# A change to a kernel

A Trainium2 kernel in raw Bass. Each change is traced through the code before it is run; then its result is given, and at the end why.

## The inputs

From the reference program:

~~~python
kernel_name = 'mk_xattn_ffn_d1_seqx_r8_0a059a'
~~~

The reference program's inputs, by name, type and shape:

~~~text
x: float32 [4, 256, 256]
ctx_1024: float32 [4, 256, 128]
L0_xattn_in_proj_w: float32 [256, 128]
L0_xattn_conv_w: float32 [256, 4]
L0_xattn_conv_b: float32 [256]
L0_xattn_x_proj_w: float32 [40, 256]
L0_xattn_dt_proj_w: float32 [256, 8]
L0_xattn_dt_proj_b: float32 [256]
L0_xattn_A_log: float32 [256, 16]
L0_xattn_D: float32 [256]
L0_ffn_Wg: float32 [256, 8]
L0_ffn_w1: float32 [8, 256, 1024]
L0_ffn_w2: float32 [8, 1024, 256]
~~~

## The kernel

This version passes the check below. Parts that the changes do not touch are left out, as marked.

~~~python
from contextlib import ExitStack
import numpy as np
import concourse.bass as bass
from concourse import mybir
F32 = mybir.dt.float32
F32R = mybir.dt.float32r
BF16 = mybir.dt.bfloat16
U32 = mybir.dt.uint32
ALU = mybir.AluOpType
ACT = mybir.ActivationFunctionType
AX = mybir.AxisListType
P = 128
B, L, DM = 4, 256, 256
DC = 128
DI, DS, TAPS, DR = 256, 16, 4, 8
EC = DI // P
T = B * L
TILES = T // P
BT = L // P
NE, TOPK, DFF = 8, 2, 1024
CAP = (5 * T * TOPK // NE + 3) // 4
SLOTS = NE * CAP
# ... lines 23 to 25 left out
KC = DM // P
ROW = DM + 2
DROPPED = 8192.0
EPS = 1e-5
CB, DSK, CONVW, ALOG = 0, 1, 2, 2 + TAPS
# ... lines 31 to 44 stand in the diff
W1_LATER = 4
EXP_SET = "natural_log_exp_and_others"
YBANK, CBANK, BBANK, WBANK, DABANK = 0, 1, 2, 3, 4
V0BANK = DABANK + 3
def cols(b):
    return slice(b * L, (b + 1) * L)
def tiles_of(b):
    return slice(b * BT, (b + 1) * BT)
def build(nc, x, ctx_t, inproj_t, xproj_t, dt_small, conv_w, chan, wg, w1, w2, consts, slot_numbers, sel,
          out):
    xe_dram = nc.dram_tensor("expert_rows", [SLOTS, ROW], F32, kind="Internal").ap()
    b_dram = nc.dram_tensor("b_rows", [B, DS, L], F32, kind="Internal").ap()
    with ExitStack() as ctx:
        def alloc(stack, name, shape, dt=F32):
            return stack.enter_context(nc.sbuf_tensor(name, shape, dt))
        def sb(name, shape, dt=F32):
            return alloc(ctx, name, shape, dt)
        cst = sb("cst", [P, NCONST])
# ... lines 63 to 65 left out
        wgs = sb("wgs", [P, KC, NE])
        w1raw = sb("w1raw", [P, KC, DFF])
# ... lines 68 to 72 left out
        tri = sb("tri", [P, P], BF16)
        ones = sb("ones", [P, P], BF16)
        onesf = sb("onesf", [P, P])
        fill = sb("fill", [P, ROW])
# ... lines 77 to 81 left out
        rz = sb("rz", [P, TILES])
        nmz = sb("nmz", [P, TILES])
# ... lines 84 to 100 stand in the diff
        gates = sb("gates", [P, NE * ET, 1])
        dst = sb("dst", [P, NE * ET, 1], U32)
# ... lines 103 to 108 left out
        def sm(name, shape, dt=F32):
            return alloc(scan_mem, name, shape, dt)
# ... lines 111 to 116 left out
        ctxs = sm("ctxs", [DC, T])
        xps = sm("xps", [P, EC, XPC])
# ... lines 119 to 128 stand in the diff
        h = [sm(f"h{i}", [P, EC, 2, L]) for i in range(HRING)]
        hc = [sm(f"hc{i}", [P, EC, 2, L]) for i in range(SUMS)]
# ... lines 131 to 144 left out
        ps = ctx.enter_context(nc.psum_tensor("ps", [P, 8, 2 * L], F32))
        y = ps[:, YBANK, :].rearrange("p (t e) -> p t e", e=DI)
        def by_chunk(bank):
            return ps[:, bank, :].rearrange("p (c t) -> p c t", c=EC)
# ... lines 149 to 162 stand in the diff
        @block.sync
        def _(sp):
# ... lines 165 to 194 stand in the diff
            spread_b(3)
            x1_to_out(1)
            sp.wait_ge(s["delta_done"], EC * B)
            sp.dma_start(w1raw[:], w1[0]).then_inc(s["w1_in"], 16)
# ... lines 199 to 232 left out
        def _(pool):
# ... lines 234 to 251 left out
            pool.wait_ge(s["fill_made"], 1)
            z_rstd(1, tiles_of(0))
            nc.gpsimd.tensor_copy(tri[:], cst[:, CTRI:CTRI + P])
# ... lines 255 to 269 stand in the diff
                ).then_inc(s["dbu_done"], 1)
            def softplus_d(b):
                pool.wait_ge(s["sp_exp"], b + 1)
                nc.gpsimd.tensor_scalar(spd, spe, 1.0, -1.0, ALU.add, ALU.add).then_inc(s["sp_d"], 1)
            def softplus(b):
                pool.wait_ge(s["sp_t"], b + 1)
                pool.wait_ge(s["sp_d"], b + 1)
                nc.gpsimd.tensor_tensor(spt, spt, spd, ALU.subtract).then_inc(s["sp_w"], 1)
                pool.wait_ge(s["sp_ln"], b + 1)
                pool.wait_ge(s["sp_w"], b + 1)
                nc.gpsimd.tensor_tensor(delta[:, :, cols(b)], spl, spt, ALU.add).then_inc(s["delta_done"], EC)
            def delta_u(b):
                pool.wait_ge(s["delta_done"], EC * (b + 1))
                nc.gpsimd.tensor_tensor(du[:, :, cols(b)], delta[:, :, cols(b)], u[:, :, cols(b)], ALU.mult
                                        ).then_inc(s["du_done"], 1)
# ... lines 285 to 292 left out
            def send(b):
                pool.wait_ge(s["gates_done"], b + 1)
                pool.wait_ge(s["slots_done"], b + 1)
                for j in range(b * BT, (b + 1) * BT):
                    pool.wait_ge(s["xn_done"], j + 1)
                    for k in range(TOPK):
                        nc.gpsimd.indirect_dma_start(
                            xe_dram, bass.IndirectOffsetOnAxis(ap=sloti[:, j, k:k + 1], axis=0),
                            xrow[:, j, k, :], None, bounds_check=SLOTS - 1, oob_is_err=False
                        ).then_inc(s["scattered1" if b == B - 1 else "scattered0"], 16)
            for j in range(1, STEPS):
                b, p = divmod(j - DRING, PAIRS)
# ... lines 305 to 327 stand in the diff
            pool.wait_ge(s["xe_in"], 32)
            send(B - 1)
            def low_w2(e, m):
                fs = slice(m * FP, (m + 1) * FP)
                pool.wait_ge(s["w2hi_done"], WP * e + m + 1)
# ... lines 333 to 363 left out
        def _(act):
# ... lines 365 to 369 left out
            def z_silu(tiles, scaled):
                act.wait_ge(s["z_scale"], scaled)
                for j in tiles:
                    ins = nc.scalar.activation(zs[:, j, :], xnat[:, j, :], ACT.Silu,
                                               bias=nmz[:, j:j + 1], scale=rz[:, j:j + 1])
                ins.then_inc(s["zs_done"], 1)
            def u_silu(b, bank):
                act.wait_ge(s["conv_psum"], b)
# ... lines 378 to 390 stand in the diff
                    act.wait_ge(s["delta_done"], EC * b)
                nc.scalar.activation(spe, by_chunk(bank), ACT.Abs).then_inc(s["sp_abs"], 1)
                act.wait_ge(s["sp_abs"], b + 1)
                nc.scalar.activation(spe, spe, ACT.Exp, scale=-1.0).then_inc(s["sp_exp"], 1)
            def logs(b):
                act.wait_ge(s["sp_exp"], b + 1)
                nc.scalar.activation(spl, spe, ACT.Ln, bias=1.0).then_inc(s["sp_ln"], 1)
# ... lines 398 to 401 left out
            def b_copy(j):
                act.wait_ge(s["b_psum"], j + 1)
                nc.scalar.activation(bsb[0][:, 2 * j:2 * j + 2, :], by_chunk(BBANK), ACT.Copy
                                     ).then_inc(s["b_done"], 1)
# ... lines 406 to 417 left out
            def x1_turned(b):
                act.wait_ge(s["xt_psum"], b + 1)
# ... lines 420 to 451 stand in the diff
            act.wait_ge(s["ch_in"], 16)
            for c in range(EC):
                act.wait_ge(s["cv_done"], c + 1)
                nc.scalar.activation(u[:, c, cols(0)], conv0[:, c, :], ACT.Silu, bias=ch[:, c, CB:CB + 1]
# ... lines 456 to 509 stand in the diff
                fs = slice(m * FP, (m + 1) * FP)
                act.wait_ge(s["w2_in"], 16 * (e + 1))
                act.wait_ge(s["o_psum"], e)
                nc.scalar.activation(w2hi[:, fs, :], w2raw[:, fs, :], ACT.Copy).then_inc(s["w2hi_done"], 1)
            def rows_hi(e):
                act.wait_ge(s["xet_psum"], e + KC)
# ... lines 516 to 546 left out
        def _(pe):
            pe.wait_ge(s["fill_made"], 1)
            def keep_clock(n, bank):
                for _ in range(n):
                    nc.tensor.matmul(ps[:, bank, 0:P], onesf[:], onesf[:], start=True, stop=True)
            def x_proj(b, c, bank):
                return nc.tensor.matmul(ps[0:XPC, bank, 0:L], xps[:, c, :], u[:, c, cols(b)],
                                        start=(c == 0), stop=(c == EC - 1))
            def dt_bias(bank):
                for c in range(EC):
                    nc.tensor.matmul(by_chunk(bank)[:, c, :], dts[0:1, 2 * DI + c * P:2 * DI + (c + 1) * P],
                                     onesf[0:1, 0:1].to_broadcast([1, L]), start=(c == 0), stop=False,
                                     skip_group_check=True)
            def dt_part(b, k, bank):
                for c in range(EC):
                    ins = nc.tensor.matmul(by_chunk(bank)[:, c, :], wdt[:, k, c * P:(c + 1) * P],
                                           u[:, k, cols(b)], start=False, stop=(k == EC - 1),
                                           skip_group_check=True)
                return ins
# ... lines 566 to 573 left out
            def z_turn(b):
                for n in range(2 * BT):
                    j, c = 2 * b + n // 2, n % 2
                    ins = nc.tensor.transpose(
                        ps[:, WBANK, n * P:(n + 1) * P],
                        zs[:, 2 * b + c, (j % 2) * P:(j % 2 + 1) * P], ident)
# ... lines 580 to 586 stand in the diff
                if j:
                    pe.wait_ge(s["b_done"], j)
                cast(BBANK, 2 * j, 0).then_inc(s["b_psum"], 1)
            def c_cast(g):
                b, p = divmod(g, PAIRS)
                pe.wait_ge(s["stack_done"], b + 1)
                if g:
                    pe.wait_ge(s["mult_done"], g)
                cast(CBANK, DS + 2 * p, b).then_inc(s["c_psum"], 1)
# ... lines 596 to 610 left out
            def turn_x1(b):
                pe.wait_ge(s["x1_done"], b + 1)
                for c in range(KC):
                    for t in range(BT):
                        ins = nc.tensor.transpose(
                            ps[:, BBANK, (2 * c + t) * P:(2 * c + t + 1) * P],
                            x1[:, b * BT + t, c * P:(c + 1) * P], ident)
                ins.then_inc(s["xt_psum"], 1)
            def logits(b):
                pe.wait_ge(s["wg_done"], 1)
                pe.wait_ge(s["xt_done"], b + 1)
                for t in range(BT):
                    for c in range(KC):
                        ins = nc.tensor.matmul(ps[:, BBANK, t * NE:(t + 1) * NE],
                                               xnt[:, c, t * P:(t + 1) * P], wgs[:, c, :],
                                               start=(t == 0 and c == 0), stop=(c == KC - 1),
# ... lines 627 to 645 stand in the diff
                nc.tensor.matmul(ps[:, bank, 0:L], inps[:, c * P:(c + 1) * P], ctxs[:, cols(0)],
                                 start=True, stop=True).then_inc(s["xe0_psum"], 1)
            pe.wait_ge(s["dts_in"], 16)
            for k in range(EC):
                ins = nc.tensor.matmul(ps[:, YBANK, k * DI:(k + 1) * DI], dts[:, DI + k * P:DI + (k + 1) * P],
# ... lines 651 to 682 stand in the diff
                    c_cast(g + 1)
                if p == 0:
                    if b == 0:
                        pe.wait_ge(s["a_done"], 1)
                        pe.wait_ge(s["u_done"], 2 * EC)
                    else:
# ... lines 689 to 720 stand in the diff
                if b + 2 < B and p in (6, 7):
# ... lines 722 to 738 stand in the diff
                    nc.tensor.matmul(ps[:, 6 + c, t * P:t * P + EROWS[t]],
# ... lines 740 to 756 stand in the diff
                nc.tensor.matmul(out_, hi_a, lo_b, start=False, stop=False)
                return nc.tensor.matmul(out_, lo_a, hi_b, start=False, stop=stop)
            def turn_rows(e):
                pe.wait_ge(s["xe_in"], 32 * (e + 1))
# ... lines 761 to 843 left out
        def _(dve):
            linked = [0]
            def link(ins):
                linked[0] += 1
                ins.then_inc(s["dve_step"], 1)
                dve.wait_ge(s["dve_step"], linked[0])
# ... lines 850 to 852 left out
            def z_stats(tiles):
# ... lines 854 to 856 left out
            def z_variance(tiles, ins):
# ... lines 858 to 862 left out
                nc.vector.tensor_scalar(vz[:, ts], mvz[:, ts, 1], EPS, None, ALU.add).then_inc(s["z_stats"], 1)
            def z_scales(n, tiles):
# ... lines 865 to 880 stand in the diff
                if b:
                    dve.wait_ge(s["delta_done"], EC * b)
                nc.vector.scalar_tensor_tensor(out=spt, in0=by_chunk(bank), scalar=0.0, in1=spe,
                                               op0=ALU.max, op1=ALU.add).then_inc(s["sp_t"], 1)
# ... lines 885 to 887 left out
            for k in range(TAPS):
                for c, bank in ((0, WBANK), (1, CBANK)):
# ... lines 890 to 892 left out
                    else:
                        dve.wait_ge(s["cv_step"], EC * (k - 1) + c + 1)
                        ins = nc.vector.scalar_tensor_tensor(
                            out=conv0[:, c, k:L], in0=ps[:, bank, 0:L - k], scalar=tap, in1=conv0[:, c, k:L],
                            op0=ALU.mult, op1=ALU.add)
# ... lines 898 to 913 stand in the diff
            dve.wait_ge(s["sp_w"], 1)
            dve.wait_ge(s["sp_ln"], 1)
            for c in range(EC):
                nc.vector.tensor_tensor(delta[:, c, cols(0)], spl[:, c, :], spt[:, c, :], ALU.add
                                        ).then_inc(s["delta_done"], 1)
# ... lines 919 to 959 left out
            def variance(b, ins):
# ... lines 961 to 965 left out
                nc.vector.tensor_scalar(vx[:, tiles], mvx[:, tiles, 1], EPS, None, ALU.add
                                        ).then_inc(s["ln_var"], 1)
# ... lines 968 to 1022 stand in the diff
                if g + 1 < STEPS:
                    scan(g + 1)
                mult(g)
# ... lines 1026 to 1033 stand in the diff
                        dve.wait_ge(s["x_in"], 16)
                    if p in (1, 2, 3):
                        ins = z_stats(range(2 * p, 2 * p + 2))
                    if p == 3:
                        z_variance(range(BT, TILES), ins)
# ... lines 1039 to 1052 stand in the diff
            dve.wait_ge(s["gate_done"], B)
# ... lines 1054 to 1059 stand in the diff
                if first:
                    dve.wait_ge(s["meta_in"], 32)
                else:
                    dve.wait_ge(s["xe_in"], 32 * (e + 1))
# ... lines 1064 to 1108 left out
            link(nc.vector.tensor_tensor(key[:], slot[:, tiles, 0], slot[:, tiles, 1], ALU.min))
            dve.wait_ge(s["numbers_in"], 16)
            for t in range(BT):
                nc.vector.tensor_scalar(takes[:, t, :], numbers[:], key[:, t:t + 1], None, ALU.is_equal
                                        ).then_inc(s["takes_done"], 1)
            for m in range(WP):
                low_w1(0, m)
            for c in range(KC):
                dve.wait_ge(s["xthi_done"], c + 1)
                nc.vector.tensor_tensor(xtlo[:, c, 0:CAP], ps[:, 6 + c, 0:CAP], xthi[:, c, 0:CAP].bitcast(F32),
                                        ALU.subtract).then_inc(s["xtlo_done"], 1)
# ... lines 1120 to 1122 left out
            expert(NE - 1, False, True)
            gated_rows(NE - 1)
# ... lines 1125 to 1131 stand in the diff
        a = np.asarray(a)
        return a.reshape(a.shape[0] // P, P, -1).transpose(1, 0, 2)
    x_proj = np.asarray(L0_xattn_x_proj_w).T
    chan = np.concatenate([np.asarray(a).reshape(DI, -1) for a in (
        L0_xattn_conv_b, L0_xattn_D, L0_xattn_conv_w, L0_xattn_A_log)], axis=1)
# ... lines 1137 to 1140 left out
    consts = np.zeros((P, NCONST), np.float32)
    consts[:, CID:CID + P] = np.eye(P)
    consts[:, CTRI:CTRI + P] = np.triu(np.ones((P, P)), 1)
# ... lines 1144 to 1157 stand in the diff
        "wg": by_chunk(L0_ffn_Wg),
        "w1": np.asarray(L0_ffn_w1).reshape(NE, KC, P, DFF).transpose(0, 2, 1, 3),
# ... lines 1160 to 1166 stand in the diff
    for name, a in arrays.items():
        a = np.ascontiguousarray(a)
        feed["in_" + name] = a
        ins[name] = nc.dram_tensor("in_" + name, a.shape, mybir.dt.from_np(a.dtype), kind="ExternalInput").ap()
# ... lines 1171 to 1174 left out
~~~

## The check

Each version is built for the chip and then run in the instruction-level simulator with its race detector on. The run must end, and the outputs must be finite and agree with the reference within bounds. A version can fail by a data race, a semaphore race, a deadlock, NaN or inf, wrong values, a read of memory that it has not written, or a refusal by the build. The simulator fills memory that was never written with NaN and refuses most reads of bytes that still belong to an earlier tile.

## Change 1, to the kernel above

~~~diff
--- before.py
+++ after.py
@@ -31,14 +31,17 @@
 NCH = ALOG + DS
 CID, CTRI, CDST = 0, P, 2 * P
 CIOTA = CDST + TILES
-NCONST = CIOTA + NE
+CBASE = CIOTA + NE
+CEND = CBASE + BT * NE
+NCONST = CEND + BT * NE
 BC = 2 * DS
-XPC = 3 * BC
+XPC = 2 * BC
 WP = 4
 FP = FC // WP
 PAIRS = DS // 2
 STEPS = B * PAIRS
 DRING = 4
+CASTS = 2
 HRING = 3
 SUMS = 2
 SLOTS_DA = 2
@@ -84,17 +87,15 @@
         vx = sb("vx", [P, TILES])
         rx = sb("rx", [P, TILES])
         nmx = sb("nmx", [P, TILES])
-        lg = sb("lg", [P, TILES, NE])
         top = sb("top", [P, TILES, NE])
         etop = sb("etop", [P, TILES, NE])
         topi = sb("topi", [P, TILES, NE], U32)
-        topf = sb("topf", [P, TILES, TOPK])
         rsum = sb("rsum", [P, TILES])
-        oh = sb("oh", [P, TILES, TOPK, NE])
+        oh = sb("oh", [P, TILES, TOPK, NE], BF16)
         ohc = sb("ohc", [P, TILES, TOPK, NE])
-        cum = sb("cum", [P, BT, NE])
-        multi = sb("multi", [P, TILES, NE], BF16)
-        pos = sb("pos", [P, TILES, TOPK])
+        over = sb("over", [P, BT, NE])
+        place_of = sb("place_of", [P, BT, NE])
+        ntop = sb("ntop", [P, TILES])
         slot = sb("slot", [P, TILES, TOPK])
         key = sb("key", [P, BT])
         sloti = sb("sloti", [P, TILES, TOPK], U32)
@@ -119,10 +120,9 @@
         u = sm("u", [P, EC, T])
         delta = sm("delta", [P, EC, T])
         du = sm("du", [P, EC, T])
-        sels = sm("sels", [XPC, BC * P], BF16)
-        stack = sm("stack", [XPC, T], BF16)
-        rest = sm("rest", [XPC, L])
-        brow = sm("brow", [DS, L])
+        sels = sm("sels", [XPC, BC], F32R)
+        stack = sm("stack", [XPC, T], F32R)
+        brow = sm("brow", [XPC, L])
         xnt = sm("xnt", [P, KC, BT * P])
         bsb = [sm(f"bsb{i}", [P, DS, L]) for i in range(2)]
         dbu = [sm(f"dbu{i}", [P, EC, 2, L]) for i in range(DRING)]
@@ -149,14 +149,14 @@
         def decays(r):
             return ps[:, DABANK + 2 * r:DABANK + 2 * r + 2, :]
         s = {n: ctx.enter_context(nc.semaphore(n)) for n in (
-            "ctx_in0 ctx_in inp_in dts_in xps_in x_in0 x_in small_in sel_in w1_in w2_in xe_in fill_made xe_filled "
+            "ctx_in0 ctx_in inp_in dts_in xps_in x_in0 x_in small_in sel_in sel_done w1_in w2_in xe_in fill_made xe_filled "
             "cw_in ch_in cw_done a_done const_done xe0_psum wdt_psum wdt_done cv_step cv_done conv_psum u_done "
             "xp_psum hi_done brow_done brow_out b_lo_in b_hi_in stack_done v_psum "
             "sp_abs sp_exp sp_ln sp_d sp_t sp_w delta_done du_done a_exp a_neg "
             "z_stats z_rstd z_scale zs_done zt_psum zt_done wg_psum wg_done "
             "b_psum b_done c_psum da_done scan_done dbu_done first_dbu mult_done ysum_done "
-            "gate_done x1_done ln_var ln_rstd ln_scale xn_done xt_psum xt_done lg_psum lg_done top_sub top_exp "
-            "multi_done pos_psum pos_done gates_done slots_done scattered0 scattered1 takes_done numbers_in meta_in "
+            "gate_done x1_done ln_var ln_rstd ln_scale xn_done xt_psum xt_done lg_psum top_bias top_exp "
+            "oh_done pos_psum gates_done slots_done scattered0 scattered1 takes_done numbers_in meta_in "
             "w1hi_done w1lo_done w2hi_done w2lo_done xet_psum xthi_done xtlo_done meta_done "
             "h_psum hthi_done htlo_done o_psum o_done r_psum so_far_set so_far_in0 so_far_in1 so_far_in2 r_done res_out x1_out dve_step").split()}
         block = ctx.enter_context(nc.Block())
@@ -165,30 +165,29 @@
             sp.dma_start(ctxs[:, cols(0)], ctx_t[:, cols(0)]).then_inc(s["ctx_in0"], 16)
             sp.dma_start(xps[:], xproj_t).then_inc(s["xps_in"], 16)
             sp.dma_start(xnat[:, tiles_of(0), :], x[:, tiles_of(0), :]).then_inc(s["x_in0"], 16)
-            sp.dma_start(sels[:], sel).then_inc(s["sel_in"], 16)
+            sp.dma_start(brow[0:XPC, 0:BC], sel).then_inc(s["sel_in"], 16)
             sp.dma_start(cst[:], consts).then_inc(s["small_in"], 16)
             sp.dma_start(wgs[:], wg).then_inc(s["small_in"], 16)
             sp.dma_start(ctxs[:, L:T], ctx_t[:, L:T]).then_inc(s["ctx_in"], 16)
             sp.dma_start(xnat[:, BT:TILES, :], x[:, BT:TILES, :]).then_inc(s["x_in"], 16)
             sp.dma_start(numbers[:], slot_numbers).then_inc(s["numbers_in"], 16)
-            sp.wait_ge(s["fill_made"], 1)
-            sp.wait_ge(s["delta_done"], EC)
-            sp.dma_start(xe_dram.rearrange("(t p) r -> p t r", p=P),
-                         fill[:, None, :].to_broadcast([P, SLOTS // P, ROW])).then_inc(s["xe_filled"], 16)
             def spread_b(b):
-                sp.wait_ge(s["brow_done"], b)
-                sp.dma_start(b_dram[b], brow[:]).then_inc(s["brow_out"], 16)
-                sp.wait_ge(s["brow_out"], 16 * b)
+                sp.wait_ge(s["brow_done"], b + 1)
+                sp.dma_start(b_dram[b], brow[0:DS, :]).then_inc(s["brow_out"], 16)
+                sp.wait_ge(s["brow_out"], 16 * (b + 1))
                 if b >= 2:
                     sp.wait_ge(s["dbu_done"], PAIRS * (b - 1) - 1)
-                for name, n0 in (("b_lo_in", 0), ("b_hi_in", PAIRS)):
-                    ns = slice(n0, n0 + PAIRS)
-                    sp.dma_start(bsb[b % 2][:, ns, :], b_dram[b:b + 1, ns, :].to_broadcast([P, PAIRS, L])
+                for name, n0, n1 in (("b_lo_in", 0 if b else 2 * CASTS, PAIRS), ("b_hi_in", PAIRS, DS)):
+                    sp.dma_start(bsb[b % 2][:, n0:n1, :], b_dram[b:b + 1, n0:n1, :].to_broadcast([P, n1 - n0, L])
                                  ).then_inc(s[name], 16)
             def x1_to_out(b):
                 sp.wait_ge(s["x1_done"], b + 1)
                 sp.dma_start(out[cols(b)].rearrange("(t p) d -> p t d", p=P), x1[:, tiles_of(b), :]
                              ).then_inc(s["x1_out"], 16)
+            spread_b(0)
+            sp.wait_ge(s["fill_made"], 1)
+            sp.dma_start(xe_dram.rearrange("(t p) r -> p t r", p=P),
+                         fill[:, None, :].to_broadcast([P, SLOTS // P, ROW])).then_inc(s["xe_filled"], 16)
             spread_b(1)
             spread_b(2)
             x1_to_out(0)
@@ -255,15 +254,31 @@
             for j in range(TILES):
                 ins = nc.gpsimd.tensor_copy(xrow[:, j, :, DM + 1], cst[:, CDST + j:CDST + j + 1].to_broadcast([P, TOPK]))
             ins.then_inc(s["const_done"], 1)
+            def quiet(g):
+                b, p = divmod(g, PAIRS)
+                pool.wait_ge(s["mult_done"], g + 1)
+                if b == 0 and p == 3:
+                    pool.wait_ge(s["z_stats"], 2)
+                if b == 0 and p == 6:
+                    pool.wait_ge(s["z_scale"], 2)
+                if b >= 1:
+                    if p == (1 if b == B - 1 else 2):
+                        pool.wait_ge(s["ln_var"], b)
+                    if p == (3 if b == B - 1 else 5):
+                        pool.wait_ge(s["ln_scale"], b)
+                    if p == (4 if b == B - 1 else 6):
+                        pool.wait_ge(s["gates_done"], b)
             def drive(j):
                 b, p = divmod(j, PAIRS)
                 pool.wait_ge(s["du_done"], b + 1)
-                if b == 0:
+                if j < CASTS:
                     pool.wait_ge(s["b_done"], j + 1)
                 else:
-                    pool.wait_ge(s["b_lo_in" if p < PAIRS // 2 else "b_hi_in"], 16 * b)
-                if j >= DRING:
-                    pool.wait_ge(s["scan_done"], SLOTS_DA + j - DRING + 1)
+                    pool.wait_ge(s["b_lo_in" if p < PAIRS // 2 else "b_hi_in"], 16 * (b + 1))
+                if j == DRING:
+                    pool.wait_ge(s["scan_done"], SLOTS_DA + 1)
+                if j > DRING:
+                    quiet(j - DRING - 1)
                 nc.gpsimd.tensor_tensor(
                     dbu[j % DRING][:], du[:, :, None, cols(b)].to_broadcast([P, EC, 2, L]),
                     bsb[b % 2][:, None, 2 * p:2 * p + 2, :].to_broadcast([P, EC, 2, L]), ALU.mult
@@ -305,23 +320,19 @@
                 if b == 0:
                     if p == 3:
                         z_rstd(2, slice(BT, TILES))
-                    if p == 4:
-                        softplus_d(1)
-                        softplus(1)
-                        delta_u(1)
+                if b >= 0 and b + 1 < B and p == 3:
+                    softplus_d(b + 1)
+                    softplus(b + 1)
+                    delta_u(b + 1)
                 if b >= 1:
                     if p == 0:
                         add_x(b - 1)
                     if p == 2:
                         row_rstd(b - 1)
-                    if p == 3 and b + 1 < B:
-                        softplus_d(b + 1)
-                        softplus(b + 1)
-                        delta_u(b + 1)
-                    if p == 1 and b >= 2:
-                        if b == 2:
+                    if p == 7:
+                        if b == 1:
                             pool.wait_ge(s["xe_filled"], 16)
-                        send(b - 2)
+                        send(b - 1)
                 drive(j)
             send(B - 2)
             row_rstd(B - 1)
@@ -378,13 +389,13 @@
                 for c in range(EC):
                     nc.scalar.activation(u[:, c, cols(b)], by_chunk(bank)[:, c, :], ACT.Silu,
                                          bias=ch[:, c, CB:CB + 1]).then_inc(s["u_done"], 1)
-            def hi_rows(b, bank):
+            def hi_rows(b):
                 act.wait_ge(s["xp_psum"], b + 1)
-                nc.scalar.activation(stack[:, cols(b)], ps[0:XPC, bank, 0:L], ACT.Copy).then_inc(s["hi_done"], 1)
-            def b_rows(b, bank):
-                if b >= 2:
-                    act.wait_ge(s["brow_out"], 16 * (b - 1))
-                nc.scalar.activation(brow[:], ps[0:DS, bank, 0:L], ACT.Copy).then_inc(s["brow_done"], 1)
+                nc.scalar.activation(stack[:, cols(b)], ps[0:XPC, BBANK, 0:L], ACT.Copy).then_inc(s["hi_done"], 1)
+            def b_rows(b):
+                if b:
+                    act.wait_ge(s["brow_out"], 16 * b)
+                nc.scalar.activation(brow[0:DS, :], ps[0:DS, BBANK, 0:L], ACT.Copy).then_inc(s["brow_done"], 1)
             def decay_exps(b, bank):
                 act.wait_ge(s["v_psum"], b + 1)
                 if b:
@@ -420,32 +431,25 @@
                 if b:
                     act.wait_ge(s["lg_psum"], b)
                 nc.scalar.activation(xnt[:], by_chunk(BBANK), ACT.Copy).then_inc(s["xt_done"], 1)
-            def logits_out(b):
-                act.wait_ge(s["lg_psum"], b + 1)
-                nc.scalar.activation(lg[:, tiles_of(b), :],
-                                     ps[:, BBANK, 0:BT * NE].rearrange("p (t e) -> p t e", e=NE),
-                                     ACT.Copy).then_inc(s["lg_done"], 1)
-            def counts_out(b):
-                act.wait_ge(s["pos_psum"], b + 1)
-                if b:
-                    act.wait_ge(s["slots_done"], b)
-                nc.scalar.activation(cum[:], ps[:, BBANK, 0:BT * NE].rearrange("p (t e) -> p t e", e=NE),
-                                     ACT.Copy).then_inc(s["pos_done"], 1)
             def normalise(j):
                 act.wait_ge(s["ln_scale"], j // BT + 1)
                 nc.scalar.activation(xrow[:, j, :, 0:DM],
                                      x1[:, j:j + 1, :].to_broadcast([P, TOPK, DM]), ACT.Identity,
                                      bias=nmx[:, j:j + 1], scale=rx[:, j:j + 1]).then_inc(s["xn_done"], 1)
             def top_exp(b):
-                act.wait_ge(s["top_sub"], b + 1)
-                nc.scalar.activation(etop[:, tiles_of(b), :], etop[:, tiles_of(b), :], ACT.Exp
-                                     ).then_inc(s["top_exp"], 1)
+                act.wait_ge(s["top_bias"], b + 1)
+                for j in range(b * BT, (b + 1) * BT):
+                    ins = nc.scalar.activation(etop[:, j, :], top[:, j, :], ACT.Exp, bias=ntop[:, j:j + 1],
+                                               scale=rx[:, j:j + 1])
+                ins.then_inc(s["top_exp"], 1)
             def split_w1(e, m):
                 fs = slice(m * FP * P, (m + 1) * FP * P)
                 act.wait_ge(s["w1_in"], 16 * (e + 1))
                 act.wait_ge(s["h_psum"], FC * e)
                 nc.scalar.activation(w1hi[:, :, fs], w1raw[:, :, fs], ACT.Copy
                                      ).then_inc(s["w1hi_done"], 1)
+            act.wait_ge(s["sel_in"], 16)
+            nc.scalar.activation(sels[:], brow[0:XPC, 0:BC], ACT.Copy).then_inc(s["sel_done"], 1)
             act.wait_ge(s["wdt_psum"], 1)
             nc.scalar.activation(wdt[:], ps[:, YBANK, :].rearrange("p (k d) -> p k d", k=EC), ACT.Copy
                                  ).then_inc(s["wdt_done"], 1)
@@ -456,54 +460,45 @@
                                      ).then_inc(s["u_done"], 1)
             nc.scalar.preload_act_table_set(EXP_SET)
             nc.scalar.activation(anegs[:], ch[:, :, ALOG:ALOG + DS], ACT.Exp).then_inc(s["a_exp"], 1)
-            hi_rows(0, BBANK)
             decay_exps(0, V0BANK)
+            hi_rows(0)
+            act.wait_ge(s["sel_done"], 1)
+            b_rows(0)
+            logs(0)
             b_copy(0)
-            logs(0)
             b_copy(1)
             act.wait_ge(s["a_neg"], 1)
             decay(0)
             decay(1)
-            b_copy(2)
             for g in range(STEPS):
                 b, p = divmod(g, PAIRS)
                 if g + 2 < STEPS:
                     decay(g + 2)
-                if g + 3 < PAIRS:
-                    b_copy(g + 3)
                 nb = b + 1
                 if nb < B:
-                    bank = WBANK if b == 0 else BBANK
                     if p == 0:
                         nc.scalar.preload_act_table(ACT.Silu)
                         u_silu(nb, YBANK if b == 0 else WBANK)
                         z_silu(range(2 * b, TILES if b == 2 else 2 * b + 2), 1 if b == 0 else 2)
                         nc.scalar.preload_act_table_set(EXP_SET)
                     if p == 2:
-                        hi_rows(nb, bank)
-                        b_rows(nb, bank)
-                    if p == (4 if b == 0 else 2):
+                        hi_rows(nb)
+                        b_rows(nb)
                         decay_exps(nb, WBANK)
                         logs(nb)
                 if p == 6:
                     z_turned(b)
                 if b >= 1:
-                    early = 1 if b == B - 1 else 0
-                    if p == 4 - early:
+                    if p == (2 if b == B - 1 else 4):
                         x1_turned(b - 1)
-                    if p == 5 - early:
-                        logits_out(b - 1)
-                    if p == 7 - early:
+                    if p == (4 if b == B - 1 else 6):
                         top_exp(b - 1)
-                        counts_out(b - 1)
                         for j in range((b - 1) * BT, b * BT):
                             normalise(j)
             for m in range(WP):
                 split_w1(0, m)
             x1_turned(B - 1)
-            logits_out(B - 1)
             top_exp(B - 1)
-            counts_out(B - 1)
             for j in range((B - 1) * BT, TILES):
                 normalise(j)
             def split_w2(e, m):
@@ -580,7 +575,8 @@
                 ins.then_inc(s["zt_psum"], 1)
             def cast(bank, n0, b):
                 for i in range(2):
-                    ins = nc.tensor.matmul(ps[:, bank, i * L:(i + 1) * L], sels[:, (n0 + i) * P:(n0 + i + 1) * P],
+                    n = n0 + i
+                    ins = nc.tensor.matmul(ps[:, bank, i * L:(i + 1) * L], sels[:, n:n + 1].to_broadcast([XPC, P]),
                                            stack[:, cols(b)], start=(i == 0), stop=True, skip_group_check=True)
                 return ins
             def b_cast(j):
@@ -627,19 +623,21 @@
                                                skip_group_check=True)
                 ins.then_inc(s["lg_psum"], 1)
             def counts(b):
-                pe.wait_ge(s["multi_done"], b + 1)
-                pe.wait_ge(s["lg_done"], b + 1)
+                pe.wait_ge(s["oh_done"], b + 1)
                 before = ps[:, BBANK, 0:BT * NE].rearrange("p (t e) -> p t e", e=NE)
-                mb = multi[:, tiles_of(b), :]
-                last = nc.tensor.matmul(before, tri[:], mb, start=True, stop=False, skip_group_check=True)
-                for t in range(1, BT):
-                    last = nc.tensor.matmul(before[:, t:BT, :], ones[:], mb[:, 0:BT - t, :],
-                                            start=False, stop=False, skip_group_check=True)
-                for j in range(b * BT):
-                    last = nc.tensor.matmul(before, ones[:], multi[:, j:j + 1, :].to_broadcast([P, BT, NE]),
-                                            start=False, stop=False, skip_group_check=True)
+                nc.tensor.matmul(before, onesf[0:1, :], cst[0:1, CBASE:CBASE + BT * NE].rearrange("p (t e) -> p t e", e=NE),
+                                 start=True, stop=False, skip_group_check=True)
+                for k in range(TOPK):
+                    last = nc.tensor.matmul(before, tri[:], oh[:, tiles_of(b), k, :], start=False, stop=False,
+                                            skip_group_check=True)
+                    for t in range(1, BT):
+                        last = nc.tensor.matmul(before[:, t:BT, :], ones[:], oh[:, b * BT:(b + 1) * BT - t, k, :],
+                                                start=False, stop=False, skip_group_check=True)
+                    for j in range(b * BT):
+                        last = nc.tensor.matmul(before, ones[:], oh[:, j:j + 1, k, :].to_broadcast([P, BT, NE]),
+                                                start=False, stop=False, skip_group_check=True)
                 last.then_inc(s["pos_psum"], 1)
-            keep_clock(11, V0BANK)
+            keep_clock(5, V0BANK)
             pe.wait_ge(s["inp_in"], 16)
             pe.wait_ge(s["ctx_in0"], 16)
             for c, bank in ((0, WBANK), (1, CBANK)):
@@ -651,32 +649,34 @@
                                        dts[:, 0:DI], start=(k == 0), stop=True, skip_group_check=True)
             ins.then_inc(s["wdt_psum"], 1)
             dt_bias(V0BANK)
+            keep_clock(7, BBANK)
+            pe.wait_ge(s["wdt_done"], 1)
+            for k in range(EC):
+                pe.wait_ge(s["u_done"], k + 1)
+                ins = dt_part(0, k, V0BANK)
+            ins.then_inc(s["v_psum"], 1)
+            def project(b):
+                for c in range(EC):
+                    ins = x_proj(b, c, BBANK)
+                ins.then_inc(s["xp_psum"], 1)
             pe.wait_ge(s["xps_in"], 16)
-            pe.wait_ge(s["wdt_done"], 1)
-            for c in range(EC):
-                pe.wait_ge(s["u_done"], c + 1)
-                ins = x_proj(0, c, BBANK)
-                if c == EC - 1:
-                    ins.then_inc(s["xp_psum"], 1)
-                ins = dt_part(0, c, V0BANK)
-            ins.then_inc(s["v_psum"], 1)
+            project(0)
             pe.wait_ge(s["small_in"], 32)
             for c in range(KC):
                 ins = nc.tensor.matmul(ps[:, CBANK, 0:NE], onesf[:], wgs[:, c, :], start=(c == 0),
                                        stop=(c == KC - 1))
             ins.then_inc(s["wg_psum"], 1)
-            pe.wait_ge(s["sel_in"], 16)
+            pe.wait_ge(s["sel_done"], 1)
             pe.wait_ge(s["stack_done"], 1)
+            pe.wait_ge(s["brow_done"], 1)
             b_cast(0)
-            pe.wait_ge(s["wg_done"], 1)
-            c_cast(0)
             b_cast(1)
             pe.wait_ge(s["ctx_in"], 16)
             pe.wait_ge(s["cw_done"], 1)
             conv(1, 0, YBANK)
-            b_cast(2)
+            pe.wait_ge(s["wg_done"], 1)
+            c_cast(0)
             conv(1, 1, YBANK)
-            b_cast(3)
             for g in range(STEPS):
                 b, p = divmod(g, PAIRS)
                 if g + 1 < STEPS:
@@ -689,32 +689,21 @@
                         pe.wait_ge(s["gate_done"], b)
                     open_sums(b)
                 add_state(g, range(BT)).then_inc(s["ysum_done"], 1)
-                if g + 4 < PAIRS:
-                    b_cast(g + 4)
                 nb = b + 1
-                if nb < B:
-                    if p == 1:
-                        pe.wait_ge(s["u_done"], EC * (nb + 1))
-                        bank = WBANK if b == 0 else BBANK
-                        if b == 1:
-                            pe.wait_ge(s["b_done"], PAIRS)
-                        if b == 2:
-                            pe.wait_ge(s["pos_done"], 1)
-                        for c in range(EC):
-                            ins = x_proj(nb, c, bank)
-                        ins.then_inc(s["xp_psum"], 1)
-                    if p == (3 if b == 0 else 1):
-                        if b == 0:
-                            pe.wait_ge(s["stack_done"], 2)
-                            pe.wait_ge(s["brow_done"], 1)
-                        dt_bias(WBANK)
-                        dt_part(nb, 0, WBANK)
-                        dt_part(nb, 1, WBANK).then_inc(s["v_psum"], 1)
+                if nb < B and p == 1:
+                    pe.wait_ge(s["u_done"], EC * (nb + 1))
+                    if b < 2:
+                        pe.wait_ge(s["b_done"], CASTS)
+                    else:
+                        pe.wait_ge(s["slots_done"], b - 1)
+                    project(nb)
+                    dt_bias(WBANK)
+                    dt_part(nb, 0, WBANK)
+                    dt_part(nb, 1, WBANK).then_inc(s["v_psum"], 1)
                 if p == 5:
                     pe.wait_ge(s["zs_done"], min(b + 1, B - 1))
                     if nb < B:
                         pe.wait_ge(s["sp_t"], nb + 1)
-                        pe.wait_ge(s["sp_abs"], nb + 1)
                     else:
                         pe.wait_ge(s["zt_done"], b)
                     z_turn(b)
@@ -722,17 +711,16 @@
                     pe.wait_ge(s["zt_done"], b + 1)
                     conv(b + 2, p - 6, WBANK)
                 if b >= 1:
-                    early = 1 if b == B - 1 else 0
-                    if p == 3 - early:
+                    if p == (1 if b == B - 1 else 3):
                         if nb < B:
                             pe.wait_ge(s["stack_done"], nb + 1)
-                            pe.wait_ge(s["brow_done"], nb)
+                            pe.wait_ge(s["brow_done"], nb + 1)
                         else:
-                            pe.wait_ge(s["pos_done"], b - 1)
+                            pe.wait_ge(s["slots_done"], b - 1)
                         turn_x1(b - 1)
-                    if p == 4 - early:
+                    if p == (2 if b == B - 1 else 4):
                         logits(b - 1)
-                    if p == 6 - early:
+                    if p == (3 if b == B - 1 else 5):
                         counts(b - 1)
             def place_rows(c):
                 for t in range(ET):
@@ -740,17 +728,17 @@
                                      xe[0:EROWS[t], t, c * P:(c + 1) * P],
                                      cst[0:EROWS[t], CID:CID + EROWS[t]], start=(t == 0), stop=False,
                                      skip_group_check=True)
+            pe.wait_ge(s["slots_done"], B - 1)
             pe.wait_ge(s["scan_done"], SLOTS_DA + STEPS)
+            keep_clock(4, DABANK)
+            turn_x1(B - 1)
+            keep_clock(4, DABANK)
+            logits(B - 1)
             pe.wait_ge(s["xe_in"], 32)
             place_rows(0)
-            pe.wait_ge(s["pos_done"], B - 1)
-            turn_x1(B - 1)
+            counts(B - 1)
             place_rows(1)
-            logits(B - 1)
-            keep_clock(8, CBANK)
-            counts(B - 1)
-            keep_clock(8, CBANK)
-            pe.wait_ge(s["pos_done"], B)
+            pe.wait_ge(s["slots_done"], B)
             pe.wait_ge(s["zt_done"], B)
             def split_mm(out_, hi_a, lo_a, hi_b, lo_b, start, stop):
                 nc.tensor.matmul(out_, hi_a, hi_b, start=start, stop=False)
@@ -865,16 +853,11 @@
                 dve.wait_ge(s["z_rstd"], n)
                 nc.vector.scalar_tensor_tensor(out=nmz[:, tiles], in0=mvz[:, tiles, 0], scalar=-1.0, in1=rz[:, tiles],
                                                op0=ALU.mult, op1=ALU.mult).then_inc(s["z_scale"], 1)
-            def parts(b, bank):
-                bs = cols(b)
+            def lo_rows(b):
                 dve.wait_ge(s["hi_done"], b + 1)
-                if b:
-                    dve.wait_ge(s["brow_done"], b)
-                link(nc.vector.tensor_tensor(rest[:], ps[0:XPC, bank, 0:L], stack[:, bs], ALU.subtract))
-                nc.vector.tensor_copy(stack[BC:2 * BC, bs], rest[BC:2 * BC, :])
-                link(nc.vector.tensor_copy(stack[2 * BC:3 * BC, bs], rest[2 * BC:3 * BC, :]))
-                nc.vector.tensor_tensor(stack[2 * BC:3 * BC, bs], rest[2 * BC:3 * BC, :],
-                                        stack[2 * BC:3 * BC, bs], ALU.subtract
+                dve.wait_ge(s["brow_done"], b + 1)
+                nc.vector.tensor_tensor(stack[BC:2 * BC, cols(b)], ps[BC:2 * BC, BBANK, 0:L],
+                                        stack[BC:2 * BC, cols(b)].bitcast(F32), ALU.subtract
                                         ).then_inc(s["stack_done"], 1)
             def softplus_t(b, bank):
                 dve.wait_ge(s["sp_exp"], b + 1)
@@ -898,16 +881,12 @@
                     ins.then_inc(s["cv_done" if k == TAPS - 1 else "cv_step"], 1)
             dve.wait_ge(s["a_exp"], 1)
             nc.vector.tensor_scalar(anegs[:], anegs[:], -1.0, None, ALU.mult).then_inc(s["a_neg"], 1)
-            parts(0, BBANK)
             dve.wait_ge(s["x_in0"], 16)
             z_variance(range(BT), z_stats(range(BT)))
-            dve.wait_ge(s["wg_psum"], 1)
-            nc.vector.scalar_tensor_tensor(
-                out=wgs[:], in0=ps[:, CBANK:CBANK + 1, 0:NE].to_broadcast([P, KC, NE]), scalar=-1.0 / DM, in1=wgs[:],
-                op0=ALU.mult, op1=ALU.add).then_inc(s["wg_done"], 1)
             dve.wait_ge(s["sp_exp"], 1)
             nc.vector.tensor_scalar(spd, spe, 1.0, -1.0, ALU.add, ALU.add).then_inc(s["sp_d"], 1)
             softplus_t(0, V0BANK)
+            lo_rows(0)
             dve.wait_ge(s["sp_d"], 1)
             dve.wait_ge(s["sp_t"], 1)
             nc.vector.tensor_tensor(spt, spt, spd, ALU.subtract).then_inc(s["sp_w"], 1)
@@ -968,55 +947,55 @@
             def choose(b):
                 tiles = tiles_of(b)
                 js = range(b * BT, (b + 1) * BT)
-                dve.wait_ge(s["lg_done"], b + 1)
+                dve.wait_ge(s["lg_psum"], b + 1)
+                def lg(j):
+                    return ps[:, BBANK, (j % BT) * NE:(j % BT + 1) * NE]
                 for j in js:
-                    ins = nc.vector.max(top[:, j, :], lg[:, j, :])
+                    ins = nc.vector.max(top[:, j, :], lg(j))
                 link(ins)
                 for j in js:
-                    ins = nc.vector.max_index(topi[:, j, :], top[:, j, :], lg[:, j, :])
+                    ins = nc.vector.max_index(topi[:, j, :], top[:, j, :], lg(j))
                 link(ins)
-                link(nc.vector.tensor_copy(topf[:, tiles, :], topi[:, tiles, 0:TOPK]))
-                link(nc.vector.tensor_tensor(
+                nc.vector.tensor_tensor(
                     oh[:, tiles, :, :],
                     cst[:, None, None, CIOTA:CIOTA + NE].to_broadcast([P, BT, TOPK, NE]),
-                    topf[:, tiles, :, None].to_broadcast([P, BT, TOPK, NE]), ALU.is_equal))
-                nc.vector.tensor_tensor(multi[:, tiles, :], oh[:, tiles, 0, :], oh[:, tiles, 1, :], ALU.add
-                                        ).then_inc(s["multi_done"], 1)
-                link(nc.vector.tensor_tensor(etop[:, tiles, :], top[:, tiles, :],
-                                             top[:, tiles, 0:1].to_broadcast([P, BT, NE]),
-                                             ALU.subtract))
+                    topi[:, tiles, 0:TOPK, None].to_broadcast([P, BT, TOPK, NE]), ALU.is_equal
+                ).then_inc(s["oh_done"], 1)
                 dve.wait_ge(s["ln_rstd"], b + 1)
-                nc.vector.tensor_tensor(etop[:, tiles, :], etop[:, tiles, :],
-                                        rx[:, tiles, None].to_broadcast([P, BT, NE]), ALU.mult
-                                        ).then_inc(s["top_sub"], 1)
+                nc.vector.scalar_tensor_tensor(out=ntop[:, tiles], in0=top[:, tiles, 0], scalar=-1.0,
+                                               in1=rx[:, tiles], op0=ALU.mult, op1=ALU.mult
+                                               ).then_inc(s["top_bias"], 1)
                 nc.vector.scalar_tensor_tensor(out=nmx[:, tiles], in0=mvx[:, tiles, 0], scalar=-1.0,
                                                in1=rx[:, tiles], op0=ALU.mult, op1=ALU.mult
                                                ).then_inc(s["ln_scale"], 1)
             def place(b):
                 tiles = tiles_of(b)
+                dve.wait_ge(s["pos_psum"], b + 1)
+                at = ps[:, BBANK, 0:BT * NE].rearrange("p (t e) -> p t e", e=NE)
+                link(nc.vector.tensor_tensor(over[:], at, cst[:, CEND:CEND + BT * NE].rearrange("p (t e) -> p t e", e=NE),
+                                             ALU.is_ge))
+                link(nc.vector.scalar_tensor_tensor(out=place_of[:], in0=over[:], scalar=DROPPED, in1=at,
+                                                    op0=ALU.mult, op1=ALU.add))
+                link(nc.vector.tensor_tensor(ohc[:, tiles, :, :], oh[:, tiles, :, :],
+                                             place_of[:, :, None, :].to_broadcast([P, BT, TOPK, NE]), ALU.mult))
+                link(nc.vector.tensor_reduce(slot[:, tiles, :], ohc[:, tiles, :, :], AX.X, ALU.add))
                 dve.wait_ge(s["top_exp"], b + 1)
+                nc.vector.tensor_copy(sloti[:, tiles, :], slot[:, tiles, :]).then_inc(s["slots_done"], 1)
                 link(nc.vector.tensor_reduce(rsum[:, tiles], etop[:, tiles, :], AX.X, ALU.add))
                 link(nc.vector.reciprocal(rsum[:, tiles], rsum[:, tiles]))
                 dve.wait_ge(s["const_done"], 1)
                 nc.vector.tensor_tensor(xrow[:, tiles, :, DM], etop[:, tiles, 0:TOPK],
                                         rsum[:, tiles, None].to_broadcast([P, BT, TOPK]), ALU.mult
                                         ).then_inc(s["gates_done"], 1)
-                dve.wait_ge(s["pos_done"], b + 1)
-                link(nc.vector.tensor_tensor(ohc[:, tiles, :, :], oh[:, tiles, :, :],
-                                             cum[:, :, None, :].to_broadcast([P, BT, TOPK, NE]), ALU.mult))
-                link(nc.vector.tensor_reduce(pos[:, tiles, :], ohc[:, tiles, :, :], AX.X, ALU.add))
-                link(nc.vector.scalar_tensor_tensor(out=slot[:, tiles, :], in0=topf[:, tiles, :],
-                                                    scalar=float(CAP), in1=pos[:, tiles, :],
-                                                    op0=ALU.mult, op1=ALU.add))
-                link(nc.vector.tensor_scalar(pos[:, tiles, :], pos[:, tiles, :], float(CAP), DROPPED,
-                                             ALU.is_ge, ALU.mult))
-                link(nc.vector.tensor_tensor(slot[:, tiles, :], slot[:, tiles, :], pos[:, tiles, :], ALU.add))
-                nc.vector.tensor_copy(sloti[:, tiles, :], slot[:, tiles, :]).then_inc(s["slots_done"], 1)
             def low_w1(e, m):
                 fs = slice(m * FP * P, (m + 1) * FP * P)
                 dve.wait_ge(s["w1hi_done"], WP * e + m + 1)
                 nc.vector.tensor_tensor(w1lo[:, :, fs], w1raw[:, :, fs], w1hi[:, :, fs].bitcast(F32),
                                         ALU.subtract).then_inc(s["w1lo_done"], 1)
+            dve.wait_ge(s["wg_psum"], 1)
+            nc.vector.scalar_tensor_tensor(
+                out=wgs[:], in0=ps[:, CBANK:CBANK + 1, 0:NE].to_broadcast([P, KC, NE]), scalar=-1.0 / DM, in1=wgs[:],
+                op0=ALU.mult, op1=ALU.add).then_inc(s["wg_done"], 1)
             scan(0)
             for g in range(STEPS):
                 b, p = divmod(g, PAIRS)
@@ -1026,8 +1005,8 @@
                 nb = b + 1
                 if nb < B:
                     if p == 2:
-                        parts(nb, WBANK if b == 0 else BBANK)
-                    if p == (4 if b == 0 else 3):
+                        lo_rows(nb)
+                    if p == 3:
                         softplus_t(nb, WBANK)
                 if b == 0:
                     if p == 1:
@@ -1039,14 +1018,13 @@
                     if p == 6:
                         z_scales(2, slice(BT, TILES))
                 if b >= 1:
-                    early = 1 if b == B - 1 else 0
                     if p == 0:
                         gate_y(b - 1)
-                    if p == 2:
+                    if p == (1 if b == B - 1 else 2):
                         variance(b - 1, row_stats(b - 1))
-                    if p == 5 - early:
+                    if p == (3 if b == B - 1 else 5):
                         choose(b - 1)
-                    if p == 7 - early:
+                    if p == (4 if b == B - 1 else 6):
                         place(b - 1)
             last = B - 1
             gate_y(last)
@@ -1054,6 +1032,8 @@
             nc.vector.tensor_tensor(x1[:, tiles_of(last), :], x1[:, tiles_of(last), :], xnat[:, tiles_of(last), :],
                                     ALU.add).then_inc(s["x1_done"], 1)
             variance(last, row_stats(last))
+            for m in range(WP):
+                low_w1(0, m)
             choose(last)
             place(last)
             def metas(e, first):
@@ -1125,7 +1105,6 @@
 def kernel(x, ctx_1024, L0_xattn_in_proj_w, L0_xattn_conv_w, L0_xattn_conv_b, L0_xattn_x_proj_w,
            L0_xattn_dt_proj_w, L0_xattn_dt_proj_b, L0_xattn_A_log, L0_xattn_D, L0_ffn_Wg, L0_ffn_w1,
            L0_ffn_w2):
-    import ml_dtypes
     from concourse import bacc
     from concourse.bass_utils import run_bass_kernel_spmd
     def by_chunk(a):
@@ -1144,14 +1123,13 @@
     for j in range(TILES):
         consts[:, CDST + j] = j * P + np.arange(P)
     consts[:, CIOTA:CIOTA + NE] = np.arange(NE)
-    sel = np.zeros((3, BC, BC, P), ml_dtypes.bfloat16)
-    for n in range(BC):
-        sel[:, n, n, :] = 1.0
+    consts[:, CBASE:CEND] = np.tile(CAP * np.arange(NE), BT)
+    consts[:, CEND:NCONST] = np.tile(CAP * np.arange(1, NE + 1), BT)
     arrays = {
         "x": by_chunk(np.asarray(x).reshape(T, DM)),
         "ctx_t": np.asarray(ctx_1024).reshape(T, DC).T,
         "inproj_t": np.asarray(L0_xattn_in_proj_w).T,
-        "xproj_t": by_chunk(np.concatenate([x_proj[:, DR:]] * 3, axis=1)),
+        "xproj_t": by_chunk(np.concatenate([x_proj[:, DR:]] * 2, axis=1)),
         "dt_small": dt_small,
         "conv_w": np.asarray(L0_xattn_conv_w).reshape(DI, TAPS).T,
         "chan": by_chunk(chan),
@@ -1160,7 +1138,7 @@
         "w2": np.asarray(L0_ffn_w2).reshape(NE, FC, P, DM).transpose(0, 2, 1, 3),
         "consts": consts,
         "slot_numbers": np.broadcast_to(np.arange(CAP, dtype=np.float32), (P, CAP)),
-        "sel": sel.reshape(3 * BC, BC * P),
+        "sel": np.tile(np.eye(BC, dtype=np.float32), (2, 1)),
     }
     nc = bacc.Bacc("TRN2", target_bir_lowering=False, num_devices=1)
     ins, feed = {}, {}
~~~

### Trace

1. The diff, hunk by hunk.
   - Constants: `NCONST` grows by two 16-column tables, `XPC` goes from 96 to 64, `CASTS = 2`.
   - Buffers: `lg`, `topf`, `cum`, `multi`, `pos` and `rest` go. `over`, `place_of` and `ntop` come. `oh` becomes BF16, `sels` and `stack` F32R, `brow` [64, L].
   - Semaphores: `sel_done`, `top_bias`, `oh_done` are added; `lg_done`, `pos_done`, `multi_done`, `top_sub` are removed.
   - SP: `sel` lands in `brow`, and `spread_b(0)` is added.
   - Pool: `quiet(g)` replaces most `scan_done` waits; softplus and `send` move.
   - ACT: logits and counts copies go, `top_exp` uses a bias, and `sels` is made from `brow`.
   - PE: projections now all go to `BBANK`, `counts` starts from `CBASE`, and the tail is reordered.
   - DVE: `lo_rows`, `choose` and `place` are rewritten, the `wgs` update moves, and `low_w1(0, m)` is added after `variance(last, ...)`.
   - Host: new tables, two copies of `x_proj`, an identity `sel`.

2. `brow` holds two things. The `sel` DMA writes [0:64, 0:32]; ACT waits `sel_in` 16, copies it to `sels`, then waits `sel_done` 1 before `b_rows(0)` writes rows 0:16. For b=1, `b_rows` waits `brow_out` 16, which SP's store of b=0 raises. Both reuses are closed by these waits.

3. B rows: b=0 casts fill `bsb[0]` rows 0:4, and the DMA fills 4:8 and 8:16. DVE's product for step 0 and Pool's `drive(1)` use rows 0:4 after `b_done`; `drive(2)` uses rows 4:6 after `b_lo_in` 16; `drive(4)` waits `b_hi_in` 16. Every row is written before its read.

4. Does `quiet` protect `dbu`? `drive(5)` writes slot 1, read by scan(1), and waits `mult_done` 1. DVE issues `scan(g + 1)` before `mult(g)`, so mult(0) follows scan(1); the Trainium skill's TensorE page states that DVE is strict FIFO. `drive(31)` waits `mult_done` 27, and mult(26) follows scan(27), the reader of slot 3. The order holds.

5. Can `quiet` deadlock? `drive(8)` is quiet(3) and waits `z_stats` 2, raised by DVE at g=3, which needs only dbu up to 4. `drive(18)` is quiet(13) (b=1, p=5), waiting `ln_scale` 1. `choose(0)` at g=13 needs `row_rstd(0)` from Pool at j=14, already issued. quiet(25) in `drive(30)` waits `ln_var` 3 from g=25, whose `add_x(2)` is at j=28. No cycle appears.

6. `BBANK` reuse.
   - `b_cast(0)` waits `stack_done` 1 and `brow_done` 1, so ACT and DVE have read the projection.
   - `project(1)` waits `b_done` 2.
   - `project(2)` at g=9 follows `c_cast(8)`, which waited `stack_done` 2; `lo_rows(1)` had waited hi and brow 2.
   - `project(3)` waits `slots_done` 1, after `place(0)` has read the counts.
   - `turn_x1(0)` waits `stack_done` and `brow_done` 3. `turn_x1(2)` waits `slots_done` 2, and the last `turn_x1` waits 3.
   - `counts` waits `oh_done`, which comes after the linked `max_index` reads of the logits.

   The bank is closed throughout. The removed `sp_abs` wait before `z_turn` is covered too: `sp_t` comes after `sp_exp`, which comes after `sp_abs`.

7. Routing arithmetic: CAP = (1280+3)//4 = 320, so `at` = 320e + rank. It is over when `at` ≥ 320(e+1), which is rank ≥ 320, and then 8192 is added, beyond SLOTS = 2560. This equals the old formula. `top_exp` gives exp(rx·top − rx·top0), the old value. 0/1 counts are exact in BF16. In `choose`, only one input of each DVE op is in PSUM, and the `lo_rows` operands all start at partition 32. Shapes and engines are sound.

8. Tail on PE: `keep_clock(4, DABANK)` follows `scan_done` 34, the last decay reader. `place_rows(0)` waits `xe_in` 32, which Pool's `send(B-1)` also waits for, so expert 0's rows do not depend on the last send. `low_w1(0, m)` before `choose(last)` waits `w1hi_done`, raised by ACT's `split_w1(0, m)` ahead of `x1_turned(B - 1)`. No deadlock is seen there.

9. Is the added `low_w1` a move or a second copy? The printed unchanged code after `takes_done` still has `for m in range(WP):` / `low_w1(0, m)` at the same top level. The hunk offsets agree: old 1054 to new 1032 is −22, plus two lines gives −20, and old 1125 to new 1105 is −20. Nothing between was removed, so expert 0's low parts are made twice.

10. Counts: each `low_w1` ends `.then_inc(s["w1lo_done"], 1)`. In the passing version expert 0 takes the semaphore to 4, and expert e's piece m to 4e+m+1. Now the first pass reaches 4 and the second 8, before expert 1's pieces begin; those give 9 to 12. The PE waits are in left-out lines, unchanged; the passing code's count fits 4e+m+1.

11. What follows? For e=0, PE can pass its waits after the first copy, while the second rewrites `w1lo`; the `xtlo` increments stand after that rewrite on DVE, so a wait on `xtlo_done` may order it. For e=1, waits for 5..8 are already met by the duplicate, so `w1lo_done` no longer orders PE's reads of `w1lo` against DVE's writes for expert 1. DVE's write waits `w1hi_done` 5, and PE can be released by that same ACT increment. Only an incidental PE wait that follows from a later DVE increment, in left-out lines, could still order them. Every later expert is four increments early as well. The values read could also be an older expert's low parts, but the unordered access is met first.

12. Weighing: the buffer, bank and routing changes close. The duplicate `low_w1(0, m)` leaves `w1lo_done` four ahead, so a write and a read of `w1lo` should be found unordered. The forecast is a data race, with the remaining doubt in the unseen order inside `expert`.

Verdict before the run: it fails with a data race (chance of passing: 24 in 100).

### Result

The version failed with a data race.

~~~text
RaceCondition: Single-core race (core 0)
READ(w1raw) without proper synchronization with prior op WRITE(w1raw) that updates w1_in to 32, but this READ only waited on w1_in >= 16. The prior op is SDMA packets on HWDGE queue of SP (qSPDynamicHW) engines 0,1,2,3,4,5,6,7,8,9,10,11,12,13,14,15 (#30 on engine 0).
Prior Instruction I-102 :  SP DMACopy wait:S[w1lo_done]>=4 out=[dt.float32@w1raw_set:[[2048, 128], [1, 2048]]] in=[dt.float32@in_w1_set+262144:[[2048, 128], [1, 2048]]] queue=qSPDynamicHW mode=Copy oob_is_err=True cce_op=AluOpType.bypass single_packet=False ant_dge_precooked=True  update:S[w1_in]+=16
Current Instruction I-2940 : DVE TensorTensor wait:S[w1hi_done]>=1 out=[dt.float32r@w1lo_set:[[2048, 128], [1024, 2], [1, 256]]] in=[dt.float32@w1raw_set:[[2048, 128], [1024, 2], [1, 256]], dt.float32@w1hi_set:[[2048, 128], [1024, 2], [1, 256]]] op=AluOpType.subtract  update:S[w1lo_done]++1
~~~

## Trying a fix

Steps 9 and 10 found the duplicate `low_w1(0, m)`. Its first four increments satisfy SP's `w1lo_done` >= 4, so I-102 refills `w1raw`, taking `w1_in` to 32. I-2940, DVE's second copy, waits only `w1hi_done` >= 1 and still reads `w1raw` for expert 0.

~~~diff
--- before.py
+++ after.py
@@ -1092,6 +1092,4 @@
                 nc.vector.tensor_scalar(takes[:, t, :], numbers[:], key[:, t:t + 1], None, ALU.is_equal
                                         ).then_inc(s["takes_done"], 1)
-            for m in range(WP):
-                low_w1(0, m)
             for c in range(KC):
                 dve.wait_ge(s["xthi_done"], c + 1)
~~~

Only the early loop before `choose(last)` remains, so four increments again follow expert 0's four reads of `w1raw`, and `w1lo_done` returns to the count 4e+m+1. ACT's `split_w1(0, m)` stands ahead of `x1_turned(B - 1)`, so the early loop should not deadlock. The old run stopped at the second copy, so a fault in the expert code or wrong routing values could still show. That risk is modest. Chance of passing: 87 in 100.

The patched version passed the check.

The run confirms that one `low_w1(0, m)` loop, the early one, is enough; the patched version was not run on a chip. The patch cures the fault: SP's refill again follows expert 0's last read of `w1raw` on DVE. It gives up no part of the change. Dropping the early loop instead would also leave one copy, but would take back that part of the change; that was not run. The count 4e+m+1 rests partly on left-out lines. No run tested the other hunks alone.

## Why change 1 failed

The rule: a count that frees a buffer must be reached only after the buffer's last reader, so SP's wait for `w1lo_done` >= 4 is enough only if no DVE read of expert 0's `w1raw` comes after the fourth increment. It comes from the code and the message. Before the change the later loop was the only one for expert 0, so its fourth increment came after the last read.

A chip could be harmed too: DMA and VectorE run independently, so the second pass may subtract expert 0's `w1hi` from expert 1's `w1raw` and spoil `w1lo`. Not run.

The trace in hindsight. Step 9 decided it, by finding the duplicate loop. The reported pair differs from the forecast one: steps 10 to 12 follow PE's reads of `w1lo`, through PE waits that are left out, while the message names SP's write of `w1raw` against DVE's read.

Step 8, "No deadlock is seen there", is not contradicted, but it missed that `w1lo_done` also frees `w1raw` for SP.

Step 11, "the unordered access is met first", holds only for a different access; the `w1lo` pair was not reported. Whether that pair would race too stays open; the patched version has no duplicate, so that count offset is gone.

To carry over. When a producing loop is moved earlier, check that the old copy is gone, and follow its semaphore to every waiter, the DMA that refills its source included.
